# A change to a kernel

A Trainium2 kernel in raw Bass. Each change is traced through the code before it is run; then its result is given, and at the end why.

## The inputs

From the reference program:

~~~python
kernel_name = 'mk_adj_preln_d2_adj_512_28f7ba'
~~~

The reference program's inputs, by name, type and shape:

~~~text
x: float32 [128, 128, 512]
adj: float32 [128, 128]
L0_gnn_b: float32 [128]
L1_gnn_Wq: float32 [512, 512]
L1_gnn_bq: float32 [512]
L1_gnn_Wk: float32 [512, 512]
L1_gnn_bk: float32 [512]
L1_gnn_Wv: float32 [512, 512]
L1_gnn_bv: float32 [512]
~~~

## The kernel

This version passes the check below.

~~~python
from contextlib import ExitStack
import numpy as np
import concourse.bass as bass
from concourse import mybir
ALU = mybir.AluOpType
ACT = mybir.ActivationFunctionType
F32 = mybir.dt.float32
F16 = mybir.dt.float16
U32 = mybir.dt.uint32
AX = mybir.AxisListType
P = 128
H, HD = 8, 64
GROUP = 4
RING = 8
H_SCALE = 2.0 ** 11
W_SCALE = 2.0 ** 14
P_SCALE = 2.0 ** -21
BIAS_SHARE = 2.0 ** -8
EXP_BITS = 0x7F800000
LOAD_AHEAD, MOMENTS_AHEAD, NORM_AHEAD, TURN_AHEAD, PREP_AHEAD, X1_AHEAD = 8, 6, 5, 5, 4, 1
ATTN_BEHIND, OUT_BEHIND, STORE_BEHIND = 5, 6, 7
def graph_layers(nc, x, adj, b0, wq, bq, wk, bk, wv, bv, out):
    B, N, D = x.shape
    assert N == P and D == H * HD and B % (2 * GROUP) == 0
    KC = D // P
    VW = HD + 1
    VP = HD + 2
    with ExitStack() as ctx:
        def sb(name, shape, dt=F32):
            return ctx.enter_context(nc.sbuf_tensor(name, shape, dt))
        def ps(name, shape, dt=F32):
            return ctx.enter_context(nc.psum_tensor(name, shape, dt))
        def sem(name):
            return ctx.enter_context(nc.semaphore(name))
        ident = sb("ident", [P, P])
        ones = sb("ones", [P, P])
        adj_sb = sb("adj_sb", [P, P])
        mask8 = sb("mask8", [P, P])
        adjT = sb("adjT", [P, 2, P], F16)
        w_raw = sb("w_raw", [P, 3, KC, D])
        w16 = sb("w16", [P, 3, 2, KC, D], F16)
        bqk = sb("bqk", [P, 2, KC])
        b0_col = sb("b0_col", [P, 1])
        bv_rows = sb("bv_rows", [P, D])
        peak = sb("peak", [P, 4])
        peak_all = sb("peak_all", [P, 4])
        peak_min = sb("peak_min", [P, 4])
        pow2 = sb("pow2", [P, 4])
        pow2_inv = sb("pow2_inv", [P, 4])
        pow2_inv15 = sb("pow2_inv15", [P, 4])
        pow2_invx = sb("pow2_invx", [P, 4])
        up = sb("up", [P, 4])
        down = sb("down", [P, 4])
        undo = sb("undo", [P, 3])
        redo = sb("redo", [P, 2])
        score_scale = sb("score_scale", [P, 1])
        bqk_peak = sb("bqk_peak", [P, 2])
        w_peak = sb("w_peak", [P, 2])
        bqk_up = sb("bqk_up", [P, 2, KC])
        minus_half = sb("minus_half", [P, 1])
        eps = sb("eps", [P, 1])
        plus_minus = sb("plus_minus", [P, 2])
        x_in = sb("x_in", [P, RING, D])
        xbv = sb("xbv", [P, D])
        x1 = sb("x1", [P, RING, D])
        y = sb("y", [P, 2, D])
        stats = sb("stats", [P, 2, 6])
        mean_var = sb("mean_var", [P, 2, 2])
        var_eps = sb("var_eps", [P, 2, 1])
        inv_std = sb("inv_std", [P, 2, 1])
        h_mul = sb("h_mul", [P, 2, 2])
        h_add = sb("h_add", [P, 2, 1])
        h32 = sb("h32", [P, 2, D])
        h16 = sb("h16", [P, 4, 2, D], F16)
        hT = sb("hT", [P, 2, 2, KC, GROUP, P], F16)
        a_max = sb("a_max", [P, RING, 1])
        c_col = sb("c_col", [P, RING, 1])
        qk32 = sb("qk32", [P, 2, GROUP * P])
        qkT = sb("qkT", [P, 2, 2, 2, KC, GROUP, P], F16)
        v16 = sb("v16", [P, 2, 2, GROUP, H, VP], F16)
        masked = sb("masked", [P, H, P])
        row_max = sb("row_max", [P, H])
        shifted = sb("shifted", [P, H, P])
        probs = sb("probs", [P, H, P])
        probs16 = sb("probs16", [P, 2, H, P], F16)
        probsT = sb("probsT", [P, 2, H, P], F16)
        inv_sum = sb("inv_sum", [P, 2, H // 2])
        out_scale = sb("out_scale", [P, 2, H // 2])
        attn = sb("attn", [P, 2, D])
        proj = ps("proj", [P, 4, 512])
        A_BANK, V_BANK = 2, 3
        sc = ps("sc", [P, 2, 512])
        o_ps = ps("o_ps", [P, 2, 512])
        o_view = o_ps[:, :, 0:H // 2 * VW].rearrange("p t (h e) -> p t h e", e=VW)
        x_loaded = [sem(f"x_loaded{i}") for i in range(RING)]
        y_stored = [sem(f"y_stored{i}") for i in range(2)]
        adj_loaded, bias_loaded = sem("adj_loaded"), sem("bias_loaded")
        w_loaded = [sem(f"w_loaded{j}") for j in range(3)]
        ident_step, pool_const = sem("ident_step"), sem("pool_const")
        peak_done, peak_all_done, scale_step, scale_done = sem("peak_done"), sem("peak_all_done"), sem("scale_step"), sem("scale_done")
        w_peak_done, down_done, undo_done, redo_done, bias_done, score_scale_done = (
            sem("w_peak_done"), sem("down_done"), sem("undo_done"), sem("redo_done"), sem("bias_done"), sem("score_scale_done"))
        mask_done, adjT_ready, heads_done, rests_done = sem("mask_done"), sem("adjT_ready"), sem("heads_done"), sem("rests_done")
        bn_done, mv_done, norm_step, norm_done = sem("bn_done"), sem("mv_done"), sem("norm_step"), sem("norm_done")
        h32_done, h_head_done, h_rest_done = sem("h32_done"), sem("h_head_done"), sem("h_rest_done")
        hT_done = [sem(f"hT_done{i}") for i in range(GROUP)]
        a_ready, a_evac = sem("a_ready"), sem("a_evac")
        qk_ready, qk_evac, qk_head_done, qk_rest_done = sem("qk_ready"), sem("qk_evac"), sem("qk_head_done"), sem("qk_rest_done")
        v_ready, v_head_done, v_evac = sem("v_ready"), sem("v_head_done"), sem("v_evac")
        s_ready, masked_done, max_done, shifted_done, probs_done = (
            sem("s_ready"), sem("masked_done"), sem("max_done"), sem("shifted_done"), sem("probs_done"))
        probs_head_done, probs_rest_done, probsT_done = sem("probs_head_done"), sem("probs_rest_done"), sem("probsT_done")
        o_ready, inv_sum_done, out_scale_done, o_evac = sem("o_ready"), sem("inv_sum_done"), sem("out_scale_done"), sem("o_evac")
        c_done, xc_done, x1_done, y_done = sem("c_done"), sem("xc_done"), sem("x1_done"), sem("y_done")
        def wait(eng, s, count):
            if not isinstance(count, int) or count > 0:
                eng.wait_ge(s, count)
        def in_range(base, k):
            return not isinstance(base, int) or 0 <= base + k < B
        def qk_place(k, u, part):
            return qkT[:, k // GROUP % 2, part, u // KC, u % KC, :, :].rearrange("p g n -> p (g n)")
        MATRICES = (3, 0, 2, 1)
        TAIL = [(B, k) for k in range(-ATTN_BEHIND, 0)]
        pairs_of_banks = (sc, proj[:, 0:2, :])
        def wait_transposed(eng, base, k):
            eng.wait_ge(hT_done[k % GROUP], 4 * (base + k - k % GROUP) + 16)
        def slots(eng, slot, after_first=None):
            for k in range(RING):
                slot(0, k)
                if k == 0 and after_first:
                    after_first()
            with eng.Fori(RING, B - 2 * RING + 1, RING) as base:
                for k in range(RING):
                    slot(base, k)
            for k in range(RING):
                slot(B - RING, k)
        block = ctx.enter_context(nc.Block())
        @block.sync
        def _(sp):
            def load(base, k):
                if in_range(base, k):
                    wait(sp, x1_done, base + k - RING + 1)
                    sp.dma_start(x_in[:, k % RING, :], x[base + k, :, :]).then_inc(x_loaded[k % RING], 16)
            def store(base, k):
                if in_range(base, k):
                    sp.wait_ge(y_done, base + k + 1)
                    sp.dma_start(out[base + k, :, :], y[:, k % 2, :]).then_inc(y_stored[k % 2], 16)
            load(0, 0)
            sp.dma_start(adj_sb[:, :], adj).then_inc(adj_loaded, 16)
            for k in range(1, PREP_AHEAD):
                load(0, k)
            for j, w in ((0, wq), (2, wv), (1, wk)):
                sp.dma_start(w_raw[:, j, :, :], w.rearrange("(c p) n -> p c n", p=P)).then_inc(w_loaded[j], 16)
            for k in range(PREP_AHEAD, LOAD_AHEAD):
                load(0, k)
            def transpose(base, k):
                if in_range(base, k):
                    sp.dma_start_transpose(
                        hT[:, k // GROUP % 2, :, :, k % GROUP, :].rearrange("p s c n -> p (s c) n"),
                        h16[:, k % 4, :, :].rearrange("p s n -> p (s n)")).then_inc(hT_done[k % GROUP], 16)
            def transpose_probs(base, k):
                if in_range(base, k):
                    sp.dma_start_transpose(probsT[:, :, :, :].rearrange("p s h n -> p (s h) n"),
                                           probs16[:, :, :, :].rearrange("p s h n -> p (s h n)")).then_inc(probsT_done, 16)
            def slot(base, k):
                if isinstance(base, int):
                    load(base, k + LOAD_AHEAD)
                else:
                    sp.wait_ge(o_evac, base + k - OUT_BEHIND + 1)
                    sp.dma_start(x_in[:, k % RING, :], x[base + k + LOAD_AHEAD, :, :]).then_inc(x_loaded[k % RING], 16)
                if isinstance(base, int) and in_range(base, k - ATTN_BEHIND):
                    sp.wait_ge(probs_rest_done, base + k - ATTN_BEHIND + 1)
                    wait(sp, o_ready, base + k - ATTN_BEHIND)
                transpose_probs(base, k - ATTN_BEHIND)
                if isinstance(base, int) and in_range(base, k + TURN_AHEAD):
                    m = base + k + TURN_AHEAD
                    sp.wait_ge(h_rest_done, m + 1)
                    wait(sp, qk_ready, 2 * (m - m % GROUP - GROUP))
                    wait(sp, v_ready, m + 1 - 2 * GROUP)
                transpose(base, k + TURN_AHEAD)
                store(base, k - STORE_BEHIND)
            for k in range(TURN_AHEAD):
                sp.wait_ge(h_rest_done, k + 1)
                transpose(0, k)
            slots(sp, slot)
            for k in range(-ATTN_BEHIND, 0):
                sp.wait_ge(probs_rest_done, B + k + 1)
                sp.wait_ge(o_ready, B + k)
                transpose_probs(B, k)
                store(B, k - 2)
            store(B, -2)
            store(B, -1)
            for k in range(2):
                sp.wait_ge(y_stored[k], 16 * (B // 2))
        @block.gpsimd
        def _(pool):
            pool.memset(ident[:, :], 0.0).then_inc(ident_step, 1)
            pool.memset(minus_half[:, :], -0.5).then_inc(pool_const, 1)
            pool.memset(eps[:, :], 1e-5).then_inc(pool_const, 1)
            pool.memset(plus_minus[:, 0:1], H_SCALE).then_inc(pool_const, 1)
            pool.memset(plus_minus[:, 1:2], -H_SCALE).then_inc(pool_const, 1)
            pool.wait_ge(ident_step, 1)
            pool.affine_select(out=ident[:, :], in_=ident[:, :], compare_op=ALU.not_equal, fill=1.0, base=0,
                               pattern=[[-1, P]], channel_multiplier=1).then_inc(ident_step, 1)
            pool.wait_ge(pool_const, 4)
            def norm_scales(base, k):
                if in_range(base, k):
                    r = k % 2
                    m = base + k
                    pool.wait_ge(mv_done, m + 1)
                    pool.tensor_tensor(var_eps[:, r, :], mean_var[:, r, 1:2], eps[:, :], ALU.add).then_inc(norm_step, 1)
                    pool.wait_ge(norm_step, 3 * m + 1)
                    pool.tensor_tensor(inv_std[:, r, :], var_eps[:, r, :], minus_half[:, :],
                                       ALU.pow).then_inc(norm_step, 1)
                    pool.wait_ge(norm_step, 3 * m + 2)
                    wait(pool, h_head_done, m - 1)
                    wait(pool, h32_done, m - 1)
                    pool.tensor_tensor(h_mul[:, r, :], inv_std[:, r, :].to_broadcast([P, 2]), plus_minus[:, :],
                                       ALU.mult).then_inc(norm_step, 1)
                    pool.wait_ge(norm_step, 3 * m + 3)
                    pool.tensor_tensor(h_add[:, r, :], mean_var[:, r, 0:1], h_mul[:, r, 1:2],
                                       ALU.mult).then_inc(norm_done, 1)
            def rest(base, k):
                if in_range(base, k):
                    pool.wait_ge(h32_done, base + k + 1)
                    pool.wait_ge(h_head_done, base + k + 1)
                    if in_range(base, k - 4):
                        pool.wait_ge(a_ready, base + k - 3)
                        wait_transposed(pool, base, k - 4)
                    pool.tensor_tensor(h16[:, k % 4, 1, :], h32[:, k % 2, :], h16[:, k % 4, 0, :],
                                       ALU.subtract).then_inc(h_rest_done, 1)
            def finish(base, k):
                if in_range(base, k):
                    m = base + k
                    pool.wait_ge(o_evac, m + 1)
                    pool.wait_ge(x1_done, m + 1)
                    wait(pool, y_stored[k % 2], (m - k % 2) * 8)
                    pool.tensor_tensor(y[:, k % 2, :], attn[:, k % 2, :], x1[:, k % RING, :],
                                       ALU.add).then_inc(y_done, 1)
            def add_c(base, k):
                if in_range(base, k):
                    m = base + k
                    wait(pool, y_done, m - RING + 1)
                    wait(pool, x1_done, m)
                    pool.tensor_tensor(xbv[:, :], x_in[:, k % RING, :], bv_rows[:, :], ALU.add).then_inc(xc_done, 1)
                    pool.wait_ge(xc_done, m + 1)
                    pool.wait_ge(c_done, m + 1)
                    pool.tensor_tensor(x1[:, k % RING, :], xbv[:, :],
                                       c_col[:, k % RING, :].to_broadcast([P, D]), ALU.add).then_inc(x1_done, 1)
            def qk_rest(base, k, u):
                if in_range(base, k):
                    count = 2 * (base + k) + u % 2 + 1
                    pool.wait_ge(qk_evac, count)
                    pool.wait_ge(qk_head_done, count)
                    pool.tensor_tensor(qk_place(k, u, 1), qk32[:, u % 2, :], qk_place(k, u, 0),
                                       ALU.subtract).then_inc(qk_rest_done, 1)
            def peak_over_rows(i):
                c = MATRICES[i]
                pool.wait_ge(peak_done, i + 1)
                pool.partition_all_reduce(peak_all[:, c:c + 1], peak[:, c:c + 1], P,
                                          bass.bass_isa.ReduceOp.max).then_inc(peak_all_done, 1)
            norm_scales(0, 0)
            peak_over_rows(0)
            norm_scales(0, 1)
            rest(0, 0)
            norm_scales(0, 2)
            rest(0, 1)
            norm_scales(0, 3)
            rest(0, 2)
            peak_over_rows(1)
            rest(0, 3)
            peak_over_rows(2)
            norm_scales(0, 4)
            rest(0, 4)
            norm_scales(0, 5)
            peak_over_rows(3)
            pool.wait_ge(bias_loaded, 64)
            for k in range(X1_AHEAD):
                add_c(0, k)
            assert (NORM_AHEAD, MOMENTS_AHEAD) == (5, 6)
            def slot(base, k):
                u = 2 * (k % GROUP)
                add_c(base, k + X1_AHEAD)
                rest(base, k + NORM_AHEAD)
                qk_rest(base, k, u)
                norm_scales(base, k + MOMENTS_AHEAD)
                qk_rest(base, k, u + 1)
                finish(base, k - OUT_BEHIND)
            slots(pool, slot)
            for k in range(-OUT_BEHIND, 0):
                finish(B, k)
        @block.scalar
        def _(act):
            def normalise(base, k):
                if in_range(base, k):
                    m = base + k
                    act.wait_ge(norm_done, m + 1)
                    wait(act, h_rest_done, m - 1)
                    if in_range(base, k - 4):
                        act.wait_ge(a_ready, m - 3)
                        wait_transposed(act, base, k - 4)
                    args = dict(scale=h_mul[:, k % 2, 0:1], bias=h_add[:, k % 2, :])
                    nc.scalar.activation(h32[:, k % 2, :], x_in[:, k % RING, :], ACT.Relu, **args).then_inc(h32_done, 1)
                    nc.scalar.activation(h16[:, k % 4, 0, :], x_in[:, k % RING, :], ACT.Relu, **args).then_inc(h_head_done, 1)
            def qk_out(base, k, u):
                if in_range(base, k):
                    count = 2 * (base + k) + u % 2 + 1
                    if isinstance(base, int) and base == 0 and k % GROUP % 2 == 0 and k < GROUP:
                        act.wait_ge(bias_done, u // KC + 1)
                    act.wait_ge(qk_ready, count)
                    place = proj[:, u % 2, :]
                    bias = bqk_up[:, u // KC, u % KC:u % KC + 1]
                    nc.scalar.activation(qk_place(k, u, 0), place, ACT.Identity, scale=P_SCALE, bias=bias).then_inc(qk_head_done, 1)
                    wait(act, qk_rest_done, count - 2)
                    nc.scalar.activation(qk32[:, u % 2, :], place, ACT.Identity, scale=P_SCALE, bias=bias).then_inc(qk_evac, 1)
            def v_head(base, k):
                if in_range(base, k):
                    act.wait_ge(v_ready, base + k + 1)
                    nc.scalar.activation(v16[:, 0, k // GROUP % 2, k % GROUP, :, 0:HD],
                                         proj[:, V_BANK, :].rearrange("p (h d) -> p h d", d=HD),
                                         ACT.Copy, scale=P_SCALE).then_inc(v_head_done, 1)
            def exps(base, k):
                if in_range(base, k):
                    m = base + k
                    act.wait_ge(shifted_done, m + 1)
                    wait(act, probsT_done, m * 16)
                    nc.scalar.activation(probs16[:, 0, :, :], shifted[:, :, :], ACT.Exp, scale=HD ** -0.5).then_inc(probs_head_done, 1)
                    wait(act, probs_rest_done, m)
                    nc.scalar.activation(probs[:, :, :], shifted[:, :, :], ACT.Exp, scale=HD ** -0.5).then_inc(probs_done, 1)
            def c_of(base, k):
                if in_range(base, k):
                    m = base + k
                    if isinstance(base, int) and m == 0:
                        act.wait_ge(down_done, 1)
                    act.wait_ge(a_evac, m + 1)
                    wait(act, x1_done, m - RING + 1)
                    nc.scalar.activation(c_col[:, k % RING, :], a_max[:, k % RING, :], ACT.Relu, scale=down[:, 3:4],
                                         bias=b0_col[:, :]).then_inc(c_done, 1)
            def w_head(j, batch):
                act.wait_ge(scale_done, batch + 1)
                nc.scalar.activation(w16[:, j, 0, :, :], w_raw[:, j, :, :], ACT.Identity, scale=up[:, j:j + 1]).then_inc(heads_done, 1)
            act.dma_start(b0_col[:, :], b0.rearrange("(p a) -> p a", a=1)).then_inc(bias_loaded, 16)
            act.dma_start(bqk[:, 0, :], bq.rearrange("(c p) -> p c", p=P), allow_slow_non_contiguous=True).then_inc(bias_loaded, 16)
            act.dma_start(bqk[:, 1, :], bk.rearrange("(c p) -> p c", p=P), allow_slow_non_contiguous=True).then_inc(bias_loaded, 16)
            act.dma_start(bv_rows[:, :], bv.partition_broadcast(P)).then_inc(bias_loaded, 16)
            normalise(0, 0)
            act.wait_ge(scale_done, 1)
            act.wait_ge(adjT_ready, 1)
            nc.scalar.activation(adjT[:, 0, :], proj[:, A_BANK, 0:P], ACT.Identity, scale=up[:, 3:4]).then_inc(heads_done, 1)
            for k in range(1, PREP_AHEAD):
                normalise(0, k)
            w_head(0, 1)
            normalise(0, 4)
            w_head(2, 2)
            act.wait_ge(bias_loaded, 64)
            for k in range(X1_AHEAD):
                c_of(0, k)
            def slot(base, k):
                u = 2 * (k % GROUP)
                v_head(base, k - 1)
                c_of(base, k + X1_AHEAD)
                normalise(base, k + NORM_AHEAD)
                qk_out(base, k, u)
                exps(base, k - ATTN_BEHIND)
                qk_out(base, k, u + 1)
            slots(act, slot, after_first=lambda: w_head(1, 3))
            v_head(B, -1)
            for graph in TAIL:
                exps(*graph)
        @block.vector
        def _(dve):
            def stats_of(base, k):
                if in_range(base, k):
                    m = base + k
                    dve.wait_ge(x_loaded[k % RING], 16 * 1 + (m - k % RING) * 2)
                    nc.vector.bn_stats(stats[:, k % 2, :], x_in[:, k % RING, :]).then_inc(bn_done, 1)
            def moments_wait(base, k):
                if in_range(base, k):
                    dve.wait_ge(bn_done, base + k + 1)
                    wait(dve, norm_done, base + k - 1)
            def moments_of(base, k):
                if in_range(base, k):
                    nc.vector.bn_aggr(mean_var[:, k % 2, :], stats[:, k % 2, :]).then_inc(mv_done, 1)
            def adjacency_out(base, k):
                if in_range(base, k):
                    m = base + k
                    dve.wait_ge(a_ready, m + 1)
                    wait(dve, c_done, m - RING + 1)
                    nc.vector.tensor_reduce(a_max[:, k % RING, :], proj[:, A_BANK, :], AX.X, ALU.max).then_inc(a_evac, 1)
            def v_rest(base, k):
                if in_range(base, k):
                    dve.wait_ge(v_head_done, base + k + 1)
                    nc.vector.scalar_tensor_tensor(
                        v16[:, 1, k // GROUP % 2, k % GROUP, :, 0:HD],
                        proj[:, V_BANK, :].rearrange("p (h d) -> p h d", d=HD), P_SCALE,
                        v16[:, 0, k // GROUP % 2, k % GROUP, :, 0:HD], ALU.mult, ALU.subtract).then_inc(v_evac, 1)
            def probs_rest(base, k):
                if in_range(base, k):
                    dve.wait_ge(probs_head_done, base + k + 1)
                    dve.wait_ge(probs_done, base + k + 1)
                    nc.vector.tensor_tensor(probs16[:, 1, :, :], probs[:, :, :], probs16[:, 0, :, :],
                                            ALU.subtract).then_inc(probs_rest_done, 1)
            def softmax_shift(base, k, banks=sc):
                if in_range(base, k):
                    m = base + k
                    wait(dve, shifted_done, m)
                    dve.wait_ge(s_ready, m + 1)
                    nc.vector.scalar_tensor_tensor(masked[:, :, :], banks[:, :, :].rearrange("p t (h n) -> p (t h) n", n=P),
                                                   score_scale[:, :], mask8[:, :].unsqueeze(1).to_broadcast([P, H, P]),
                                                   ALU.mult, ALU.add).then_inc(masked_done, 1)
                    dve.wait_ge(masked_done, m + 1)
                    nc.vector.tensor_reduce(row_max[:, :], masked[:, :, :], AX.X, ALU.max).then_inc(max_done, 1)
                    dve.wait_ge(max_done, m + 1)
                    wait(dve, probs_done, m)
                    nc.vector.tensor_tensor(shifted[:, :, :], masked[:, :, :],
                                            row_max[:, :].unsqueeze(2).to_broadcast([P, H, P]), ALU.subtract).then_inc(shifted_done, 1)
            def attention_out(base, k):
                if in_range(base, k):
                    m = base + k
                    if in_range(base, k + OUT_BEHIND + NORM_AHEAD):
                        dve.wait_ge(h_rest_done, m + OUT_BEHIND + NORM_AHEAD + 1)
                    dve.wait_ge(o_ready, m + 1)
                    nc.vector.reciprocal(inv_sum[:, :, :], o_view[:, :, :, HD]).then_inc(inv_sum_done, 1)
                    dve.wait_ge(inv_sum_done, m + 1)
                    nc.vector.tensor_scalar(out_scale[:, :, :], inv_sum[:, :, :], undo[:, 2:3], None,
                                            ALU.mult).then_inc(out_scale_done, 1)
                    dve.wait_ge(out_scale_done, m + 1)
                    wait(dve, y_done, m - 1)
                    nc.vector.tensor_tensor(attn[:, k % 2, :].rearrange("p (t h d) -> p t h d", t=2, d=HD),
                                            o_view[:, :, :, 0:HD],
                                            out_scale[:, :, :].unsqueeze(3).to_broadcast([P, 2, H // 2, HD]),
                                            ALU.mult).then_inc(o_evac, 1)
            def moments(k):
                stats_of(0, k)
                moments_wait(0, k)
                moments_of(0, k)
            def w_peak_of(j, i):
                dve.wait_ge(w_loaded[j], 16)
                flat = w_raw[:, j, :, :].rearrange("p c n -> p (c n)")
                if j == 2:
                    nc.vector.tensor_reduce(peak[:, 2:3], flat, AX.X, ALU.max, apply_absolute_value=True).then_inc(peak_done, 1)
                    return
                nc.vector.tensor_reduce(w_peak[:, j:j + 1], flat, AX.X, ALU.max, apply_absolute_value=True).then_inc(w_peak_done, 1)
                dve.wait_ge(w_peak_done, 2 + j)
                nc.vector.scalar_tensor_tensor(peak[:, j:j + 1], bqk_peak[:, j:j + 1], BIAS_SHARE, w_peak[:, j:j + 1],
                                               ALU.mult, ALU.max).then_inc(peak_done, 1)
            def scales_of(i):
                c = slice(MATRICES[i], MATRICES[i] + 1)
                dve.wait_ge(peak_all_done, i + 1)
                nc.vector.tensor_scalar(peak_min[:, c], peak_all[:, c], 2.0 ** -40, None, ALU.max).then_inc(scale_step, 1)
                dve.wait_ge(scale_step, 5 * i + 1)
                nc.vector.tensor_scalar(pow2[:, c].bitcast(U32), peak_min[:, c].bitcast(U32), EXP_BITS, None,
                                        ALU.bitwise_and).then_inc(scale_step, 1)
                dve.wait_ge(scale_step, 5 * i + 2)
                nc.vector.reciprocal(pow2_inv[:, c], pow2[:, c]).then_inc(scale_step, 1)
                dve.wait_ge(scale_step, 5 * i + 3)
                nc.vector.tensor_scalar(pow2_inv15[:, c], pow2_inv[:, c], 1.5, None, ALU.mult).then_inc(scale_step, 1)
                dve.wait_ge(scale_step, 5 * i + 4)
                nc.vector.tensor_scalar(pow2_invx[:, c].bitcast(U32), pow2_inv15[:, c].bitcast(U32), EXP_BITS, None,
                                        ALU.bitwise_and).then_inc(scale_step, 1)
                dve.wait_ge(scale_step, 5 * i + 5)
                nc.vector.tensor_scalar(down[:, c], pow2[:, c], 1.0 / (W_SCALE * H_SCALE), None, ALU.mult).then_inc(down_done, 1)
                nc.vector.tensor_scalar(up[:, c], pow2_invx[:, c], W_SCALE, None, ALU.mult).then_inc(scale_done, 1)
            def projection_scales(j, i):
                dve.wait_ge(down_done, i + 1)
                nc.vector.tensor_scalar(undo[:, j:j + 1], down[:, j:j + 1], 1.0 / P_SCALE, None, ALU.mult).then_inc(undo_done, 1)
                if j < 2:
                    dve.wait_ge(scale_done, i + 1)
                    nc.vector.tensor_scalar(redo[:, j:j + 1], up[:, j:j + 1], H_SCALE * P_SCALE, None, ALU.mult).then_inc(redo_done, 1)
                    dve.wait_ge(redo_done, j + 1)
                    nc.vector.tensor_scalar(bqk_up[:, j, :], bqk[:, j, :], redo[:, j:j + 1], None, ALU.mult).then_inc(bias_done, 1)
            def w_rest(j, i):
                dve.wait_ge(heads_done, i + 1)
                nc.vector.scalar_tensor_tensor(w16[:, j, 1, :, :].rearrange("p c n -> p (c n)"),
                                               w_raw[:, j, :, :].rearrange("p c n -> p (c n)"), up[:, j:j + 1],
                                               w16[:, j, 0, :, :].rearrange("p c n -> p (c n)"),
                                               ALU.mult, ALU.subtract).then_inc(rests_done, 1)
            moments(0)
            dve.wait_ge(adj_loaded, 16)
            nc.vector.tensor_reduce(peak[:, 3:4], adj_sb[:, :], AX.X, ALU.max, apply_absolute_value=True).then_inc(peak_done, 1)
            moments(1)
            scales_of(0)
            moments(2)
            dve.wait_ge(scale_done, 1)
            dve.wait_ge(heads_done, 1)
            nc.vector.scalar_tensor_tensor(adjT[:, 1, :], proj[:, A_BANK, 0:P], up[:, 3:4], adjT[:, 0, :],
                                           ALU.mult, ALU.subtract).then_inc(rests_done, 1)
            nc.vector.tensor_scalar(mask8[:, :], adj_sb[:, :], 0.0, -8e9, ALU.is_equal, ALU.mult).then_inc(mask_done, 1)
            nc.vector.memset(v16[:, 0, :, :, :, HD:VW].rearrange("p a g h e -> p (a g h) e"), 1.0).then_inc(mask_done, 1)
            moments(3)
            dve.wait_ge(bias_loaded, 64)
            nc.vector.tensor_reduce(bqk_peak[:, :], bqk[:, :, :], AX.X, ALU.max, apply_absolute_value=True).then_inc(w_peak_done, 1)
            adjacency_out(0, 0)
            w_peak_of(0, 1)
            adjacency_out(0, 1)
            scales_of(1)
            adjacency_out(0, 2)
            w_peak_of(2, 2)
            w_rest(0, 1)
            projection_scales(0, 1)
            adjacency_out(0, 3)
            moments(4)
            scales_of(2)
            w_peak_of(1, 3)
            w_rest(2, 2)
            projection_scales(2, 2)
            moments(5)
            scales_of(3)
            projection_scales(1, 3)
            dve.wait_ge(mask_done, 2)
            dve.wait_ge(undo_done, 3)
            def k_rest():
                w_rest(1, 3)
                nc.vector.tensor_tensor(score_scale[:, :], undo[:, 0:1], undo[:, 1:2], ALU.mult).then_inc(score_scale_done, 1)
                dve.wait_ge(score_scale_done, 1)
            def slot(base, k):
                softmax_shift(base, k - ATTN_BEHIND)
                v_rest(base, k - 1)
                stats_of(base, k + MOMENTS_AHEAD)
                moments_wait(base, k + MOMENTS_AHEAD)
                adjacency_out(base, k + PREP_AHEAD)
                moments_of(base, k + MOMENTS_AHEAD)
                probs_rest(base, k - ATTN_BEHIND)
                attention_out(base, k - OUT_BEHIND)
            slots(dve, slot, after_first=k_rest)
            v_rest(B, -1)
            softmax_shift(*TAIL[0], pairs_of_banks[0])
            for i, (base, k) in enumerate(TAIL):
                if i + 1 < len(TAIL):
                    softmax_shift(*TAIL[i + 1], pairs_of_banks[(i + 1) % 2])
                probs_rest(base, k)
                attention_out(base, k - 1)
            attention_out(*TAIL[-1])
        @block.tensor
        def _(pe):
            PAIRS = ((0, 0), (0, 1), (1, 0))
            def adjacency(base, k):
                if in_range(base, k):
                    pe.wait_ge(h_rest_done, base + k + 1)
                    wait(pe, a_evac, base + k)
                    for i, (s, t) in enumerate(PAIRS):
                        last = nc.tensor.matmul(proj[:, A_BANK, :], adjT[:, s, :], h16[:, k % 4, t, :],
                                                start=(i == 0), stop=(i == 2))
                    last.then_inc(a_ready, 1)
            def qk_chunk(base, k, u):
                if in_range(base, k):
                    if u == 0:
                        for i in range(GROUP):
                            wait_transposed(pe, base, k + i)
                    if isinstance(base, int) and base == 0 and k < GROUP:
                        pe.wait_ge(rests_done, 2 if u < KC else 4)
                    wait(pe, qk_evac, 2 * (base + k) - 1 + u % 2)
                    j, col = u // KC, u % KC
                    for c in range(KC):
                        for i, (s, t) in enumerate(PAIRS):
                            last = nc.tensor.matmul(proj[:, u % 2, :], w16[:, j, s, c, col * P:(col + 1) * P],
                                                    hT[:, k // GROUP % 2, t, c, :, :].rearrange("p g n -> p (g n)"),
                                                    start=(c == 0 and i == 0), stop=(c == KC - 1 and i == 2))
                    last.then_inc(qk_ready, 1)
            def v_rows(base, k):
                if in_range(base, k):
                    if isinstance(base, int) and base + k == 0:
                        pe.wait_ge(rests_done, 3)
                    wait(pe, v_evac, base + k)
                    for c in range(KC):
                        for i, (s, t) in enumerate(PAIRS):
                            last = nc.tensor.matmul(proj[:, V_BANK, :], hT[:, k // GROUP % 2, s, c, k % GROUP, :],
                                                    w16[:, 2, t, c, :], start=(c == 0 and i == 0),
                                                    stop=(c == KC - 1 and i == 2))
                    last.then_inc(v_ready, 1)
            def scores(base, k, banks=sc):
                if in_range(base, k):
                    m = base + k
                    pe.wait_ge(qk_rest_done, 2 * (m - k % GROUP + GROUP))
                    if banks is sc:
                        wait(pe, masked_done, m)
                    for c in range(KC):
                        for i, (s, t) in enumerate(PAIRS):
                            for half in range(2):
                                rows = slice(half * HD, half * HD + HD)
                                last = nc.tensor.matmul(banks[:, half, c * P:(c + 1) * P],
                                                        qkT[rows, k // GROUP % 2, s, 0, c, k % GROUP, :],
                                                        qkT[rows, k // GROUP % 2, t, 1, c, k % GROUP, :],
                                                        start=(i == 0), stop=(i == 2))
                    last.then_inc(s_ready, 1)
            def probs_times_v(base, k):
                if in_range(base, k):
                    m = base + k
                    pe.wait_ge(probsT_done, (m + 1) * 16)
                    pe.wait_ge(v_evac, m + 1)
                    wait(pe, o_evac, m)
                    for h in range(H):
                        for i, (s, t) in enumerate(PAIRS):
                            w = HD if t else VW
                            last = nc.tensor.matmul(o_view[:, h // 4, h % 4, 0:w], probsT[:, s, h % 2 * 4 + h // 2, :],
                                                    v16[:, t, k // GROUP % 2, k % GROUP, h, 0:w],
                                                    start=(i == 0), stop=(i == 2))
                    last.then_inc(o_ready, 1)
            pe.wait_ge(ident_step, 2)
            pe.wait_ge(adj_loaded, 16)
            nc.tensor.transpose(proj[:, A_BANK, 0:P], adj_sb[:, :], ident[:, :]).then_inc(adjT_ready, 1)
            pe.wait_ge(rests_done, 1)
            for k in range(PREP_AHEAD):
                adjacency(0, k)
            def slot(base, k):
                u = 2 * (k % GROUP)
                scores(base, k - ATTN_BEHIND)
                qk_chunk(base, k, u)
                qk_chunk(base, k, u + 1)
                probs_times_v(base, k - OUT_BEHIND)
                adjacency(base, k + PREP_AHEAD)
                v_rows(base, k)
            slots(pe, slot)
            scores(*TAIL[0])
            pe.wait_ge(qk_evac, 2 * B)
            scores(*TAIL[1], pairs_of_banks[1])
            probs_times_v(B, -OUT_BEHIND)
            for i, (base, k) in enumerate(TAIL):
                if i + 2 < len(TAIL):
                    pe.wait_ge(masked_done, base + k + 1)
                    scores(*TAIL[i + 2], pairs_of_banks[i % 2])
                probs_times_v(base, k)
_INS = ["x", "adj", "L0_gnn_b", "L1_gnn_Wq", "L1_gnn_bq", "L1_gnn_Wk", "L1_gnn_bk", "L1_gnn_Wv", "L1_gnn_bv"]
def kernel(**inputs):
    import concourse.bacc as _bacc
    from concourse.bass_utils import run_bass_kernel_spmd as _run
    nc = _bacc.Bacc("TRN2", target_bir_lowering=False, num_devices=1)
    arrays, args = {}, []
    for name in _INS:
        a = np.ascontiguousarray(inputs[name])
        arrays[f"in_{name}"] = a
        args.append(nc.dram_tensor(f"in_{name}", a.shape, mybir.dt.from_np(a.dtype), kind="ExternalInput").ap())
    out = nc.dram_tensor("out_x", inputs["x"].shape, F32, kind="ExternalOutput").ap()
    graph_layers(nc, *args, out)
    r = _run(nc, [arrays], core_ids=[0])
    return r.results[0]["out_x"]
~~~

## The check

Each version is built for the chip and then run in the instruction-level simulator with its race detector on. The run must end, and the outputs must be finite and agree with the reference within bounds. A version can fail by a data race, a semaphore race, a deadlock, NaN or inf, wrong values, a read of memory that it has not written, or a refusal by the build. The simulator fills memory that was never written with NaN and refuses most reads of bytes that still belong to an earlier tile.

## Change 1, to the kernel above

~~~diff
--- before.py
+++ after.py
@@ -82,8 +82,8 @@
         row_max = sb("row_max", [P, H])
         shifted = sb("shifted", [P, H, P])
         probs = sb("probs", [P, H, P])
-        probs16 = sb("probs16", [P, 2, H, P], F16)
-        probsT = sb("probsT", [P, 2, H, P], F16)
+        probs16 = sb("probs16", [P, 2, 2, H, P], F16)
+        probsT = sb("probsT", [P, 2, 2, H, P], F16)
         inv_sum = sb("inv_sum", [P, 2, H // 2])
         out_scale = sb("out_scale", [P, 2, H // 2])
         attn = sb("attn", [P, 2, D])
@@ -109,7 +109,8 @@
         v_ready, v_head_done, v_evac = sem("v_ready"), sem("v_head_done"), sem("v_evac")
         s_ready, masked_done, max_done, shifted_done, probs_done = (
             sem("s_ready"), sem("masked_done"), sem("max_done"), sem("shifted_done"), sem("probs_done"))
-        probs_head_done, probs_rest_done, probsT_done = sem("probs_head_done"), sem("probs_rest_done"), sem("probsT_done")
+        probs_head_done, probs_rest_done = sem("probs_head_done"), sem("probs_rest_done")
+        probsT_done = [sem(f"probsT_done{i}") for i in range(2)]
         o_ready, inv_sum_done, out_scale_done, o_evac = sem("o_ready"), sem("inv_sum_done"), sem("out_scale_done"), sem("o_evac")
         c_done, xc_done, x1_done, y_done = sem("c_done"), sem("xc_done"), sem("x1_done"), sem("y_done")
         def wait(eng, s, count):
@@ -155,37 +156,29 @@
                 load(0, k)
             def transpose(base, k):
                 if in_range(base, k):
+                    m = base + k
+                    sp.wait_ge(h_rest_done, m + 1)
+                    wait(sp, qk_ready, 2 * (m - m % GROUP - GROUP))
+                    wait(sp, v_ready, m + 1 - 2 * GROUP)
                     sp.dma_start_transpose(
                         hT[:, k // GROUP % 2, :, :, k % GROUP, :].rearrange("p s c n -> p (s c) n"),
                         h16[:, k % 4, :, :].rearrange("p s n -> p (s n)")).then_inc(hT_done[k % GROUP], 16)
             def transpose_probs(base, k):
                 if in_range(base, k):
-                    sp.dma_start_transpose(probsT[:, :, :, :].rearrange("p s h n -> p (s h) n"),
-                                           probs16[:, :, :, :].rearrange("p s h n -> p (s h n)")).then_inc(probsT_done, 16)
+                    sp.wait_ge(probs_rest_done, base + k + 1)
+                    wait(sp, o_ready, base + k - 1)
+                    sp.dma_start_transpose(probsT[:, k % 2, :, :, :].rearrange("p s h n -> p (s h) n"),
+                                           probs16[:, k % 2, :, :, :].rearrange("p s h n -> p (s h n)")).then_inc(probsT_done[k % 2], 16)
             def slot(base, k):
-                if isinstance(base, int):
-                    load(base, k + LOAD_AHEAD)
-                else:
-                    sp.wait_ge(o_evac, base + k - OUT_BEHIND + 1)
-                    sp.dma_start(x_in[:, k % RING, :], x[base + k + LOAD_AHEAD, :, :]).then_inc(x_loaded[k % RING], 16)
-                if isinstance(base, int) and in_range(base, k - ATTN_BEHIND):
-                    sp.wait_ge(probs_rest_done, base + k - ATTN_BEHIND + 1)
-                    wait(sp, o_ready, base + k - ATTN_BEHIND)
                 transpose_probs(base, k - ATTN_BEHIND)
-                if isinstance(base, int) and in_range(base, k + TURN_AHEAD):
-                    m = base + k + TURN_AHEAD
-                    sp.wait_ge(h_rest_done, m + 1)
-                    wait(sp, qk_ready, 2 * (m - m % GROUP - GROUP))
-                    wait(sp, v_ready, m + 1 - 2 * GROUP)
+                load(base, k + LOAD_AHEAD)
                 transpose(base, k + TURN_AHEAD)
                 store(base, k - STORE_BEHIND)
             for k in range(TURN_AHEAD):
-                sp.wait_ge(h_rest_done, k + 1)
                 transpose(0, k)
-            slots(sp, slot)
+            for k in range(B):
+                slot(0, k)
             for k in range(-ATTN_BEHIND, 0):
-                sp.wait_ge(probs_rest_done, B + k + 1)
-                sp.wait_ge(o_ready, B + k)
                 transpose_probs(B, k)
                 store(B, k - 2)
             store(B, -2)
@@ -323,8 +316,8 @@
                 if in_range(base, k):
                     m = base + k
                     act.wait_ge(shifted_done, m + 1)
-                    wait(act, probsT_done, m * 16)
-                    nc.scalar.activation(probs16[:, 0, :, :], shifted[:, :, :], ACT.Exp, scale=HD ** -0.5).then_inc(probs_head_done, 1)
+                    wait(act, probsT_done[k % 2], (m - k % 2) * 8)
+                    nc.scalar.activation(probs16[:, k % 2, 0, :, :], shifted[:, :, :], ACT.Exp, scale=HD ** -0.5).then_inc(probs_head_done, 1)
                     wait(act, probs_rest_done, m)
                     nc.scalar.activation(probs[:, :, :], shifted[:, :, :], ACT.Exp, scale=HD ** -0.5).then_inc(probs_done, 1)
             def c_of(base, k):
@@ -398,7 +391,7 @@
                 if in_range(base, k):
                     dve.wait_ge(probs_head_done, base + k + 1)
                     dve.wait_ge(probs_done, base + k + 1)
-                    nc.vector.tensor_tensor(probs16[:, 1, :, :], probs[:, :, :], probs16[:, 0, :, :],
+                    nc.vector.tensor_tensor(probs16[:, k % 2, 1, :, :], probs[:, :, :], probs16[:, k % 2, 0, :, :],
                                             ALU.subtract).then_inc(probs_rest_done, 1)
             def softmax_shift(base, k, banks=sc):
                 if in_range(base, k):
@@ -417,8 +410,6 @@
             def attention_out(base, k):
                 if in_range(base, k):
                     m = base + k
-                    if in_range(base, k + OUT_BEHIND + NORM_AHEAD):
-                        dve.wait_ge(h_rest_done, m + OUT_BEHIND + NORM_AHEAD + 1)
                     dve.wait_ge(o_ready, m + 1)
                     nc.vector.reciprocal(inv_sum[:, :, :], o_view[:, :, :, HD]).then_inc(inv_sum_done, 1)
                     dve.wait_ge(inv_sum_done, m + 1)
@@ -518,9 +509,9 @@
                 v_rest(base, k - 1)
                 stats_of(base, k + MOMENTS_AHEAD)
                 moments_wait(base, k + MOMENTS_AHEAD)
+                probs_rest(base, k - ATTN_BEHIND)
                 adjacency_out(base, k + PREP_AHEAD)
                 moments_of(base, k + MOMENTS_AHEAD)
-                probs_rest(base, k - ATTN_BEHIND)
                 attention_out(base, k - OUT_BEHIND)
             slots(dve, slot, after_first=k_rest)
             v_rest(B, -1)
@@ -586,13 +577,13 @@
             def probs_times_v(base, k):
                 if in_range(base, k):
                     m = base + k
-                    pe.wait_ge(probsT_done, (m + 1) * 16)
+                    pe.wait_ge(probsT_done[k % 2], (m - k % 2) * 8 + 16)
                     pe.wait_ge(v_evac, m + 1)
                     wait(pe, o_evac, m)
                     for h in range(H):
                         for i, (s, t) in enumerate(PAIRS):
                             w = HD if t else VW
-                            last = nc.tensor.matmul(o_view[:, h // 4, h % 4, 0:w], probsT[:, s, h % 2 * 4 + h // 2, :],
+                            last = nc.tensor.matmul(o_view[:, h // 4, h % 4, 0:w], probsT[:, k % 2, s, h % 2 * 4 + h // 2, :],
                                                     v16[:, t, k // GROUP % 2, k % GROUP, h, 0:w],
                                                     start=(i == 0), stop=(i == 2))
                     last.then_inc(o_ready, 1)
~~~

### Trace

1. Hunks in order.
- `probs16` and `probsT` gain a two-slot dimension.
- `probsT_done` becomes a list of two semaphores.
- SP: `transpose` and `transpose_probs` carry their own waits. The `o_ready` count drops to `base + k - 1`, `slot` is reordered, and the `Fori` gives way to `for k in range(B)`.
- ACT `exps`: slot `k % 2` and a per-parity count.
- DVE `probs_rest`: slot `k % 2`. `attention_out` loses its `h_rest_done` wait. `probs_rest` moves ahead of `adjacency_out`.
- PE `probs_times_v`: slot `k % 2` and a per-parity wait.

2. Space, in bytes per partition.
- Constants up to `adjT`: 2560. `w_raw` and `w16`: 49152. `bqk`, `b0_col`, `bv_rows` and small columns: about 2316. Running total 54028.
- `x_in` 16384, `xbv` 2048, `x1` 16384, `y` 4096, small 104, `h32` 4096, `h16` 8192, `hT` 16384, `a_max` and `c_col` 64: 121780.
- `qk32` 4096, `qkT` 32768, `v16` 16896, `masked` 4096, `row_max` 32, `shifted` 4096, `probs` 4096: 187860.
- `probs16` 8192, `probsT` 8192, `inv_sum` and `out_scale` 64, `attn` 4096: 208404.
- The Trainium skill's SBUF page leaves 224 − 16, about 208 KiB, or about 212,800 bytes. The margin is about 4,400 bytes, and rounding the small columns to 32 bytes costs about 500. It fits.

3. Transpose operands. `probsT[:, k % 2, :, :, :]` drops one dimension, and `"p s h n -> p (s h) n"` gives [128, 16, 128]. The source is [128, 2048] fp16, contiguous. The slot offset is 4096 bytes, so 32-byte alignment is preserved. The dtype has 2 bytes and the issuer is SP. The shapes equal the old ones, and every named slice has as many letters as dimensions.

4. Parity counts. `exps` waits for `(m - k % 2) * 8`: m=0 gives 0, m=1 gives 0, m=2 gives 16, m=3 gives 16, m=4 gives 32. Each value is all earlier transposes of that parity, so m−2 has landed. PE adds 16: m=0 gives 16, m=3 gives 32. Do negative `k` values break this? With `base` a multiple of 8 and k=−5, `k % 2` is 1 and m=base−5 is odd, so it agrees. In the tail B is a multiple of 8, so B−6 uses slot 0 and B−5 slot 1 on all four engines.

5. Could two in-flight DMAs fill one count of `probsT_done[i]`? Transpose m+2 needs `probs_rest_done` m+3. That needs head m+2, before which ACT waited for transpose m in full. It also needs `o_ready` m+1, past PE's wait for m. Only one transpose per semaphore is outstanding.

6. Reuse of `probsT`. Transpose m overwrites the slot PE read for m−2. `wait(sp, o_ready, base + k - 1)` is m−1 increments, meaning graphs 0..m−2 are finished. The lower count is exactly what two slots need. For `probs16`, head m is behind transpose m−2, and rest m waits for `probs_head_done` m+1, inheriting that order. The transpose follows the rest, and the rest follows the head. `probs` stays single and is still guarded by `wait(act, probs_rest_done, m)`.

7. The `hT` side. Transpose m overwrites the data of m−8. m=8 waits for `qk_ready` 2·(8−0−4)=8, the eight chunks of group 0, and `v_ready` 1. m=11 waits for `qk_ready` 8 and `v_ready` 4. The prologue's m=0..4 gives counts ≤ 0, which `wait` skips. `hT_done[k % GROUP]` is shared by m−4 and m, but pool `rest` for m calls `wait_transposed` for m−4 before it raises `h_rest_done`, so there is no mixing.

8. Loads. Load k+8 waits for `x1_done` ≥ k+1, so graph k has its `x1`. Behind that stand both `x_in` reads: pool's `xbv` through `xc_done`, and ACT's normalisation through c, a_evac, a_ready and h_rest, with `bn_stats` behind `norm_done`. The old `o_evac` wait is not needed for these bytes.

9. The removed DVE wait: did another DVE hazard lean on it? Candidate: `bn_stats` for k+6 in slot k overwrites `stats` read by `bn_aggr` for k+4. `v_rest(k-1)` comes first and waits for `v_head_done`. ACT reaches that head after `normalise(k+4)`, which waited for `norm_done` k+5 and hence `mv_done` k+5. In slot 0, `scales_of(3)` waits for a pool reduction issued after `norm_scales(0, 5)`, which itself waited for `mv_done` 6. For `mean_var`, `moments_wait` holds its own count. For `out_scale`, `o_ready` m+1 follows PE's `o_evac` m wait. SP's former reliance on it is replaced by explicit waits.

10. Deadlock, middle slot k=20.
- SP first waits for `probs_rest_done` 16, raised in DVE slot 20. DVE before it needs scores 15 (PE, first in slot 20), v_head 19, load 26 (SP slot 18) and `norm_done` 25 (pool slot 18).
- ACT `exps(15)` needs normalise 25, which needs `norm_done` 26 from pool slot 19. It also needs `qk_ready` 41, whose hT transposes 20..23 were issued by SP slot 18, and transpose_probs 13, SP slot 18. Nothing needs SP slot 20.
- Load 28 waits for `x1_done` 21, pool slot 19. Transpose 25 waits for `h_rest_done` 26, pool slot 20, ahead of its `finish`; its other waits are `qk_ready` 40 and `v_ready` 18, both earlier on PE.
- At k=23, transpose 28 waits for `qk_ready` 48, PE slot 23, whose transposes are older.
- Store 13 waits for `y_done` 14, pool slot 19.

11. The DVE reorder. `adjacency_out(24)` waits on PE slot 20, after `probs_times_v(14)`, since `OUT_BEHIND` is 6. That needs only transpose 14. Moving `probs_rest(15)` earlier adds waits on ACT's `exps(15)`, which step 10 reaches without `a_evac` 25: `c_of(21)` needs `a_evac` 22. The bank-2 read still waits for `a_ready`.

12. First and last trips. In slots 0–4 `transpose_probs` is skipped. Load 8 waits for `x1_done` 1, which pool's prologue supplies. Slots end at B−1 with store B−8. The tail does probs B−5 with store B−7, up to probs B−1 with store B−3, then B−2 and B−1. Store B−6 precedes transpose B−3 on SP. It needs attention_out B−6, which DVE reaches after softmax B−4 and probs_rest B−5, and none of these need transpose B−3. Every image is stored once and the final 16·(B/2) counts match.

13. Unrolling SP changes only its own stream. `base` is 0 and all indices use the absolute k with the same moduli. SP still issues every transpose, so there is one transposing stream, which satisfies the Trainium skill's DMA page.

14. Weighing. No operand, count or order is found broken. The riskiest new access is the transpose into `probsT[:, k % 2]` while PE may still read the other slot. It is closed by `wait(sp, o_ready, base + k - 1)` with the per-parity semaphores. The residual risk is the SBUF margin of about 4,400 bytes. The forecast is a pass.

Verdict before the run: it passes the check (chance of passing: 93 in 100).

### Result

The version passed the check. It also gave the right result on a Trainium2 chip.

## Why change 1 passed

A near version failed with a semaphore race:

~~~text
SemaphoreRace: SP (I-107) increments semaphore 158:probsT_done from 16 to 32 and is not ordered after PE (I-4265)'s wait for it >= 16, which can be met by SP (I-99) (incremented it to 16) and also by this update: on hardware the wait may pass after either.
~~~

From that version to this one:

~~~diff
--- before.py
+++ after.py
@@ -110,5 +110,6 @@
         s_ready, masked_done, max_done, shifted_done, probs_done = (
             sem("s_ready"), sem("masked_done"), sem("max_done"), sem("shifted_done"), sem("probs_done"))
-        probs_head_done, probs_rest_done, probsT_done = sem("probs_head_done"), sem("probs_rest_done"), sem("probsT_done")
+        probs_head_done, probs_rest_done = sem("probs_head_done"), sem("probs_rest_done")
+        probsT_done = [sem(f"probsT_done{i}") for i in range(2)]
         o_ready, inv_sum_done, out_scale_done, o_evac = sem("o_ready"), sem("inv_sum_done"), sem("out_scale_done"), sem("o_evac")
         c_done, xc_done, x1_done, y_done = sem("c_done"), sem("xc_done"), sem("x1_done"), sem("y_done")
@@ -168,5 +169,5 @@
                     wait(sp, o_ready, base + k - 1)
                     sp.dma_start_transpose(probsT[:, k % 2, :, :, :].rearrange("p s h n -> p (s h) n"),
-                                           probs16[:, k % 2, :, :, :].rearrange("p s h n -> p (s h n)")).then_inc(probsT_done, 16)
+                                           probs16[:, k % 2, :, :, :].rearrange("p s h n -> p (s h n)")).then_inc(probsT_done[k % 2], 16)
             def slot(base, k):
                 transpose_probs(base, k - ATTN_BEHIND)
@@ -316,5 +317,5 @@
                     m = base + k
                     act.wait_ge(shifted_done, m + 1)
-                    wait(act, probsT_done, (m - 1) * 16)
+                    wait(act, probsT_done[k % 2], (m - k % 2) * 8)
                     nc.scalar.activation(probs16[:, k % 2, 0, :, :], shifted[:, :, :], ACT.Exp, scale=HD ** -0.5).then_inc(probs_head_done, 1)
                     wait(act, probs_rest_done, m)
@@ -577,5 +578,5 @@
                 if in_range(base, k):
                     m = base + k
-                    pe.wait_ge(probsT_done, (m + 1) * 16)
+                    pe.wait_ge(probsT_done[k % 2], (m - k % 2) * 8 + 16)
                     pe.wait_ge(v_evac, m + 1)
                     wait(pe, o_evac, m)
~~~

Two probability transposes can now be in flight together. SP issues graph 1's after `wait(sp, o_ready, base + k - 1)`, which is 0 there and so skipped; nothing makes SP wait for graph 0's transpose to land.

The near version put both on one `probsT_done`. Its message names that semaphore: SP I-107 takes it from 16 to 32 unordered after PE I-4265's wait for 16, which I-99 was meant to meet. Those are likely graphs 1 and 0. The rule is in the Trainium skill's DMA page: engines finish separately, so two DMAs sharing a semaphore can fill a count before the first has landed. PE could then read an incomplete `probsT`.

The passing lines increment `probsT_done[k % 2]`, and PE waits for `(m - k % 2) * 8 + 16`. The next increment on that semaphore is graph m+2's. SP holds it for `o_ready` m+1, which PE raises only after its wait for m; ACT's head m+2 also waited for transpose m.

Before the change, one semaphore sufficed. SP's first and last trips waited for `o_ready` m. In the `Fori`, SP's `o_evac` wait for base+k-5 gives the same, since `o_evac` m follows `o_ready` m.

The trace in hindsight. The forecast was right. Step 5 decided it: one outstanding transpose per semaphore; step 6 adds that `o_ready` m-1 frees the `probsT` slot.
Step 11 says of `probs_times_v(14)` "That needs only transpose 14"; the code also waits for `v_evac` 15 and `o_evac` 14. Both come from DVE work ahead of `adjacency_out(24)`, so the conclusion stands.
The sum of 208404 bytes and the margin of about 4,400 in step 2 recount correctly; its "about 500" for rounding is an estimate. The pass settles that the build found room and that no deadlock arose in this run.

To carry over. When double buffering lets a second DMA start before the first is known to have landed, check that no wait meant for the first alone on a shared semaphore can be filled by both, and recount each wait if the semaphore is split by slot.
